# A change to a kernel

A Trainium2 kernel in raw Bass. Each change is traced through the code before it is run; then its result is given, and at the end why.

## The inputs

From the reference program:

~~~python
kernel_name = 'mk_adj_preln_d4_adj_r2_58a23c'
~~~

The reference program's inputs, by name, type and shape:

~~~text
x: float32 [8, 2048, 64]
adj: int32 [2048, 2048]
L0_gnn_W: float32 [64, 64]
L0_gnn_a: float32 [128, 1]
L0_gnn_gamma: float32 [2048]
L0_gnn_beta: float32 [2048]
L1_gnn_Wh: float32 [4, 64, 64]
L1_gnn_bh: float32 [4, 64]
L1_gnn_Wo: float32 [64, 256]
L1_gnn_bo: float32 [64]
L1_gnn_gamma: float32 [64]
L1_gnn_beta: float32 [64]
L2_gnn_weight: float32 [64, 64]
L2_gnn_query: float32 [64, 64]
L2_gnn_key_p: float32 [64, 64]
L3_gnn_W: float32 [64, 64]
L3_gnn_a: float32 [128, 1]
~~~

## The kernel

This version passes the check below. Parts that the changes do not touch are left out, as marked.

~~~python
import concourse.bass as bass
from concourse import mybir
from contextlib import ExitStack
F32 = mybir.dt.float32
BF16 = mybir.dt.bfloat16
I32 = mybir.dt.int32
ALU = mybir.AluOpType
ACT = mybir.ActivationFunctionType
AX = mybir.AxisListType
P = 128
B, N, D = 8, 2048, 64
NT = N // P
E = B * D
HEADS = 4
# ... lines 15 to 38 stand in the diff
    for u, un in enumerate(UNITS):
# ... lines 40 to 43 left out
BATCHES = gather_batches()
BATCH_OF = {(u, t, tab): g for g, (u, t, tab, _) in enumerate(BATCHES)}
def gathered_by(g):
# ... lines 47 to 60 stand in the diff
        def sb(name, shape, dt=F32):
            return ctx.enter_context(nc.sbuf_tensor(name, shape, dt))
        def ps(name, shape, dt=F32):
            return ctx.enter_context(nc.psum_tensor(name, shape, dt))
        def sem(name):
            return ctx.enter_context(nc.semaphore(name))
        XH = sb("XH", [P, 2 * NT * E])
        X = XH[:, 0:NT * E].rearrange("p (t e) -> p t e", t=NT)
        H = XH[:, NT * E:].rearrange("p (t e) -> p t e", t=NT)
        mask = XH[:, :].bitcast(BF16).rearrange("p (t n) -> p t n", t=NT)[:, :, :]
        arena_w = sum(ROWBUF) + CHUNK * E
# ... lines 72 to 79 stand in the diff
        at += 3 * N
        brow = arena[:, at:at + N]
# ... lines 82 to 86 left out
        def take(width, at=[0]):
            at[0] += width
            assert at[0] <= arena_w
            return arena[:, at[0] - width:at[0]]
        far_out = take(NT * E).rearrange("p (t e) -> p t e", t=NT)
        far_rows = [take(NT * RW) for _ in range(3)]
        far_pairs = [take(NT * 2).rearrange("p (t c) -> p t c", c=2) for _ in range(2)]
# ... lines 94 to 105 stand in the diff
        wload = ot[:, :, :].rearrange("p s e -> p (s e)")
        ones = own[:, 0, 0:P]
        abc = own[:, 1, 0:4 * D].rearrange("p (l o) -> p l o", l=2)
        wtmp = own[:, 2, 0:D]
        turned = aux[:, 1, 64:64 + 3 * P].rearrange("p (i c) -> p i c", i=3)
# ... lines 111 to 117 stand in the diff
        sd = sb("sd", [P, NT * B])
        bn = sb("bn", [P, 2, 16])
        ln = sb("ln", [P, 4, 4 * B])
        epsc = sb("epsc", [P, 1])
# ... lines 122 to 133 left out
        node = SI[:, :, 2 + 2 * NL:].bitcast(I32)
# ... lines 135 to 140 stand in the diff
        w_in = sem("w_in")
        iota_made = sem("iota_made")
        ident_made = sem("ident_made")
# ... lines 144 to 155 left out
        w_turned = sem("w_turned")
# ... lines 157 to 163 stand in the diff
        h_turned = sem("h_turned")
# ... lines 165 to 174 stand in the diff
        exped = sem("exped")
        attended = sem("attended")
# ... lines 177 to 180 left out
        z_turned = sem("z_turned")
# ... lines 182 to 202 left out
        dve_done_far = [sem(f"dve_done_far{u}") for u in range(len(UNITS))]
# ... lines 204 to 216 stand in the diff
            queries = un["keys"] if un["own"] is None else un["own"]
# ... lines 218 to 224 stand in the diff
                    sp.wait_ge(far_bias_made, NT * (B * u + b) + t + 1)
                    sp.dma_start(far_adj, ADJ[:, bass.ds(t, 1), :].rearrange("p o n -> p (o n)"))\
                      .then_inc(far_adj_loaded, 16)
        @block.sync
        def _(sp):
# ... lines 230 to 243 left out
            sp.dma_start(SI[:, :, :], XSV[:, :, E:]).then_inc(x_loaded, 16)
            for t in range(0, NT, 4):
                sp.dma_start(X[:, t:t + 4, :], XSV[:, t:t + 4, 0:E]).then_inc(x_loaded, 16)
            def load_own(u, t):
                o = OWN_OF[u, t]
# ... lines 249 to 285 stand in the diff
            pool.memset(ident[:, :], 0.0).then_inc(ident_made, 1)
            pool.memset(ones[:, :], 1.0).then_inc(ident_made, 1)
            pool.wait_ge(ident_made, 2)
            pool.affine_select(out=ident[:, :], in_=ident[:, :], compare_op=ALU.not_equal, fill=1.0, base=0,
                               pattern=[[-1, P]], channel_multiplier=1).then_inc(ident_made, 1)
# ... lines 291 to 293 left out
            for t in range(NT):
                pool.indirect_dma_start(out=xs, out_offset=bass.IndirectOffsetOnAxis(ap=ranki[:, t:t + 1], axis=0),
                                        in_=XR[:, t, :], in_offset=None).then_inc(scattered, 16)
# ... lines 297 to 308 stand in the diff
                pool.wait_ge(x_final, t + 1)
# ... lines 310 to 315 left out
            pool.wait_ge(flag_made, 1)
# ... lines 317 to 323 stand in the diff
                            pool.wait_ge(h2_stored, 16 * NT)
# ... lines 325 to 334 left out
        def _(act):
# ... lines 336 to 338 left out
            for i in range(2):
# ... lines 340 to 344 left out
                act.dma_start(wload[0:D, 8 * D:16 * D].rearrange("p (h i d) -> p h i d", h=HEADS, i=2)[:, :, i, :],
                              L1_Wo.rearrange("o (h d) -> o h d", h=HEADS)).then_inc(w_in, 16)
                act.dma_start(wload[D:P, (8 + i) * D:(9 + i) * D], L3_W).then_inc(w_in, 16)
                act.dma_start(turned[0:HEADS, 2, i * D:(i + 1) * D], L1_bh).then_inc(w_in, 16)
            act.dma_start(turned[0:NT, 0, :], L0_gamma.rearrange("(t p) -> t p", p=P)).then_inc(w_in, 16)
            act.dma_start(turned[0:NT, 1, :], L0_beta.rearrange("(t p) -> t p", p=P)).then_inc(w_in, 16)
            act.dma_start(abc[:, 0, :], L0_a.rearrange("a o -> (a o)").partition_broadcast(P)).then_inc(w_in, 16)
# ... lines 352 to 377 stand in the diff
                    act.activation(bn[:, (i - 1) % 2, 8:9], bn[:, (i - 1) % 2, 7:8], ACT.Sqrt,
                                   bias=epsc[:, 0:1]).then_inc(bn_rooted, 1)
                if u == 0 and 2 <= i <= NT + 1:
                    t = i - 2
                    act.wait_ge(elu_in, t + 1)
                    act.activation(aux[:, t % 2, :], aux[:, t % 2, :], ACT.Exp).then_inc(elu_exped, 1)
                if 1 <= u <= HEADS and 1 <= i <= NT:
                    h, n = u - 1, NT * (u - 1) + i - 1
                    act.wait_ge(z_turned, n + 1)
                    if n >= 2:
                        act.wait_ge(wo_made, n - 1)
                    act.activation(hT[:, n % 2, :], tps[n % 2][:, :], ACT.Identity,
                                   bias=bh[:, h:h + 1]).then_inc(zT_made, 1)
                if u == 5 and 1 <= i <= NT:
                    t = i - 1
                    act.wait_ge(z_centred, t + 1)
                    act.activation(aux[:, t % 2, :], ot[:, (5 * NT + t) % NOT, :], ACT.Square).then_inc(z_squared, 1)
                if u == 5 and 2 <= i <= NT + 1:
                    t = i - 2
                    act.wait_ge(z_var, t + 1)
                    act.activation(ln[:, 3, (t % 2) * B:(t % 2 + 1) * B], ln[:, 2, (t % 2) * B:(t % 2 + 1) * B],
                                   ACT.Sqrt, bias=epsc[:, 0:1], scale=1.0 / D).then_inc(z_rooted, 1)
            def attend_far(u):
                kw = 2 if UNITS[u]["add"] else D
                with act.Fori(0, B) as b:
                    act.wait_ge(far_kT_made, B * u + b + 1)
                    with act.Fori(0, NT) as t:
                        n = NT * (B * u + b) + t
                        act.wait_ge(far_scored, n + 1)
                        act.activation(far_q[0:kw, :], far_qT[0:kw, bass.ds(t * P, P)], ACT.Copy).then_inc(far_q_made, 1)
# ... lines 408 to 428 stand in the diff
            pe.wait_ge(w_in, W_LOADS)
# ... lines 430 to 436 left out
            pe.transpose(wps[1][:, 2 * NT:2 * NT + HEADS], turned[0:HEADS, 2, :], ident[0:HEADS, 0:HEADS])
# ... lines 438 to 462 stand in the diff
                        mm = pe.transpose(tps[n % 2][:, q * P:(q + 1) * P],
                                          ot[:, (NT + n) % NOT, q * P:(q + 1) * P], ident[:, :])
                    mm.then_inc(z_turned, 1)
                if 1 <= u <= HEADS and 2 <= i <= NT + 1:
                    n = NT * (u - 1) + i - 2
                    pe.wait_ge(zT_leaky, n + 1)
                    if n >= 2:
                        pe.wait_ge(wo_used, n - 1)
                    for q in range(4):
                        mm = pe.matmul(wps[n % 2][:, q * P:(q + 1) * P], hT[:, n % 2, q * P:(q + 1) * P],
                                       WoB[:, u - 1, :, :].rearrange("p i c -> p (i c)"),
                                       start=True, stop=True)
                    mm.then_inc(wo_made, 1)
            def attend_far(u):
# ... lines 477 to 481 left out
                with pe.Fori(0, B) as b:
# ... lines 483 to 489 left out
                    with pe.Fori(0, NT) as t:
# ... lines 491 to 497 left out
                        for c in range(NT):
                            mm = pe.transpose(pps[c // 4][:, (c % 4) * P:(c % 4 + 1) * P],
                                              far_e[:, c * P:(c + 1) * P], ident[:, :])
                        mm.then_inc(far_p_turned, 1)
                        pe.wait_ge(far_pT_made, n + 1)
                        for c in range(NT):
                            mm = pe.matmul(tps[0][:, 0:D], far_pT[:, c * P:(c + 1) * P], values[:, c, 0:D],
# ... lines 505 to 527 stand in the diff
            def run(ins):
                part[1] += 1
                ins.then_inc(dve_done[part[0]], 1)
                dve.wait_ge(dve_done[part[0]], part[1])
            def tell(ins, to, value):
                ins.then_inc(to, 1)
                dve.wait_ge(to, value)
# ... lines 535 to 537 left out
            allbad, badflag = small[:, 15, 0:1], small[:, 14, 0:1]
# ... lines 539 to 546 stand in the diff
            dve.wait_ge(w_in, W_LOADS)
# ... lines 548 to 615 left out
            def bd(ap):
# ... lines 617 to 663 stand in the diff
                    dve.wait_ge(own_loaded[o % NOWN], 16 * (o // NOWN + 1))
# ... lines 665 to 667 left out
                rows = rowbuf[g % NRB][:, 0:K * w * B]
# ... lines 669 to 672 left out
                else:
                    chunks = -(-K // CHUNK)
                    for c in range(chunks):
# ... lines 676 to 678 left out
                        last = k + n == K and un["own"] is not None
                        ins = dve.tensor_tensor(pr.rearrange("p (k e) -> p k e", k=n),
                                                rows.rearrange("p (k e) -> p k e", k=K)[:, k:k + n, :],
                                                mine.unsqueeze(1).to_broadcast([P, n, E]), ALU.mult)
                        if last:
# ... lines 684 to 692 stand in the diff
                    run(dve.scalar_tensor_tensor(S2, S, un["slope"], S, ALU.mult, ALU.max))
# ... lines 694 to 696 left out
                run(dve.scalar_tensor_tensor(S, S2, un["factor"], mb, ALU.mult, ALU.add))
# ... lines 698 to 723 stand in the diff
                    t = i - 2
# ... lines 725 to 751 left out
            def finish1(i):
                def feature(r):
                    return rows64[:, r, :].unsqueeze(1).to_broadcast([P, B, D])
                if 1 <= i <= NT:
# ... lines 756 to 762 stand in the diff
                    tell(dve.tensor_tensor(bd(o), bd(o), over_d(m, B), ALU.subtract), z_centred, t + 1)
# ... lines 764 to 778 left out
            def finish(u, i):
                if u == 0:
# ... lines 781 to 810 stand in the diff
                keys, queries = (far_rows[i][:, 0:NT * w].rearrange("p (t c) -> p t c", t=NT) for i in (0, 2))
# ... lines 812 to 814 left out
                with dve.Fori(0, B) as b:
                    m = B * u + b
                    at = [0]
                    def chain(ins, before):
                        at[0] += 1
                        ins.then_inc(done, 1)
                        dve.wait_ge(done, before + at[0])
# ... lines 822 to 838 left out
                    with dve.Fori(0, NT) as t:
                        n = NT * m + t
                        at[0] = 0
                        before = b * (ops_b + NT * ops_t) + ops_b + t * ops_t
                        dve.wait_ge(far_adj_loaded, 16 * (n + 1))
                        dve.tensor_scalar(far_bias, far_adj, 0.0, NEG, ALU.is_le, ALU.mult).then_inc(far_bias_made, 1)
# ... lines 845 to 851 stand in the diff
                        if un["slope"] is not None:
                            chain(dve.scalar_tensor_tensor(far_e, far_e, un["slope"], far_e, ALU.mult, ALU.max), before)
                        chain(dve.scalar_tensor_tensor(far_e, far_e, un["factor"], far_bias, ALU.mult, ALU.add), before)
                        chain(dve.tensor_reduce(far_sum[:, 1:2], far_e, AX.X, ALU.max), before)
                        dve.tensor_scalar(far_sum[:, 2:3], far_sum[:, 1:2], -1.0, None, ALU.mult).then_inc(far_masked, 1)
# ... lines 857 to 861 left out
                        ins.then_inc(far_pT_made, 1)
                        dve.wait_ge(far_summed, n + 2)
                        chain(dve.reciprocal(far_sum[:, 1:2], far_sum[:, 0:1]), before)
                        to = far_out[:, bass.ds(t, 1), bass.ds(b * D, D)].rearrange("p o d -> p (o d)")
# ... lines 866 to 889 stand in the diff
W_LOADS = 16 * (2 * (4 + 2 + 3) + 2 + 2 + 3)
# ... lines 891 to 908 left out
~~~

## The check

Each version is built for the chip and then run in the instruction-level simulator with its race detector on. The run must end, and the outputs must be finite and agree with the reference within bounds. A version can fail by a data race, a semaphore race, a deadlock, NaN or inf, wrong values, a read of memory that it has not written, or a refusal by the build. The simulator fills memory that was never written with NaN and refuses most reads of bytes that still belong to an earlier tile.

## Change 1, to the kernel above

~~~diff
--- before.py
+++ after.py
@@ -15,24 +15,25 @@
 EPS = 1e-5
 NEG = -9e15
 DK = float(N) ** 0.5
-SLOTS = [15, 8, 7, 7, 6, 6, 6, 5, 5, 5, 4, 4, 4, 3, 3, 2]
+SLOTS = [14, 8, 7, 7, 6, 6, 6, 5, 5, 5, 4, 4, 4, 3, 3, 2]
 NL = 16
 RW = D + 2
 XS = E + 2 + 2 * NL + 1
+H2 = -1
 UNITS = ([dict(layer=0, keys=0, values=0, own=0, w=RW, slope=0.2, factor=1.0 / DK, add=True)]
-         + [dict(layer=1, keys=1 + h, values=1 + h, own=1 + h, w=D, slope=None, factor=1.0, add=False)
+         + [dict(layer=1, keys=h, values=h, own=h, w=D, slope=None, factor=1.0, add=False)
             for h in range(HEADS)]
-         + [dict(layer=1, keys=5, values=5, own=None, w=D, slope=None, factor=1.0, add=False)]
-         + [dict(layer=2, keys=6, values=7, own=8, w=D, slope=0.01, factor=1.0, add=False)]
-         + [dict(layer=3, keys=9, values=9, own=9, w=RW, slope=0.2, factor=1.0, add=True)])
-NTAB = 10
-TABW = [RW] + [D] * 8 + [RW]
-PROJ = [([0], RW), ([1, 2, 3, 4], D), ([6, 7, 8], D), ([9], RW)]
+         + [dict(layer=1, keys=H2, values=H2, own=None, w=D, slope=None, factor=1.0, add=False)]
+         + [dict(layer=2, keys=0, values=1, own=2, w=D, slope=0.01, factor=1.0, add=False)]
+         + [dict(layer=3, keys=0, values=0, own=0, w=RW, slope=0.2, factor=1.0, add=True)])
+PROJ = [(1, RW), (HEADS, D), (3, D), (1, RW)]
 BRANCHES = [[0], [1, 2, 3, 4, 5], [6], [7]]
 ROWBUF = [SLOTS[0] * RW * B, SLOTS[0] * E, SLOTS[1] * E, SLOTS[1] * E]
 NRB = len(ROWBUF)
-CHUNK = 7
+CHUNK = 5
+NST = 3
 NOWN = 3
+NSC = 3
 NOT = 3
 def gather_batches():
     out = []
@@ -47,14 +48,24 @@
     return 16 * sum(BATCHES[i][3] for i in range(g % NRB, g + 1, NRB))
 OWNS = [(u, t) for u, un in enumerate(UNITS) for t in range(NT) if un["own"] is not None]
 OWN_OF = {ut: o for o, ut in enumerate(OWNS)}
-def stored_by(layer, parity):
-    return 16 * (NT // 2) * sum(len(PROJ[l][0]) for l in range(layer + 1))
+def stored_by(layer, slot):
+    return 16 * len(range(slot, 4 * NT * (layer + 1), NST))
+def last_used(g):
+    u, t, tab, _ = BATCHES[g - NRB]
+    return tab != UNITS[u]["values"], NT * u + t
+def act_slots(t):
+    return SLOTS[t] // 2
+LAG = {0: 3, HEADS + 1: 3, HEADS + 2: 1}
+PREP = 5
+def steps(u):
+    return NT + (LAG[u] + PREP - 1 if u in LAG else 3)
 def program(nc, x, adj, L0_W, L0_a, L0_gamma, L0_beta, L1_Wh, L1_bh, L1_Wo, L1_bo, L1_gamma, L1_beta,
             L2_weight, L2_query, L2_key, L3_W, L3_a, out):
     xs = nc.dram_tensor("xs", (N, XS), F32, kind="Internal").ap()
     keyd = nc.dram_tensor("keyd", (N,), F32, kind="Internal").ap()
     rankd = nc.dram_tensor("rankd", (N,), F32, kind="Internal").ap()
-    tabs = [nc.dram_tensor(f"tab{i}", (N, B * TABW[i]), F32, kind="Internal").ap() for i in range(NTAB)]
+    tabs = [nc.dram_tensor(f"tab{l}", (PROJ[l][0] * N, B * PROJ[l][1]), F32, kind="Internal").ap() for l in range(4)]
+    h2_table = nc.dram_tensor("h2_table", (N, E), F32, kind="Internal").ap()
     out_rows = out.rearrange("b n d -> (b n) d")
     ctx = ExitStack()
     with ctx:
@@ -72,8 +83,8 @@
         arena = sb("arena", [P, arena_w])
         rowbuf = [arena[:, sum(ROWBUF[:i]):sum(ROWBUF[:i + 1])] for i in range(NRB)]
         prod = arena[:, sum(ROWBUF):sum(ROWBUF) + CHUNK * E]
-        stage = arena[:, 0:2 * 4 * E].rearrange("p (s e) -> p s e", s=2)
-        sq = arena[:, 8 * E:16 * E].rearrange("p (s e) -> p s e", s=2)
+        stage = sb("stage", [P, NST, E])
+        sq = sb("sq", [P, E])
         XR = arena[:, 0:NT * XS].rearrange("p (t e) -> p t e", t=NT)
         at = NT * XS
         adjt = arena[:, at:at + 3 * N].bitcast(I32).rearrange("p (s n) -> p s n", s=3)
@@ -94,12 +105,12 @@
         far_kT, far_qT, far_e, far_pT, far_bias = (take(N) for _ in range(5))
         far_adj = take(N).bitcast(I32)
         far_q = take(P)
+        other = take(P)
         own = sb("own", [P, NOWN, RW * B])
         ot = sb("ot", [P, NOT, E])
         aux = sb("aux", [P, 2, E])
         hT = sb("hT", [P, 2, E])
         ident = sb("ident", [P, P])
-        other = sb("other", [P, P])
         WB = [sb("WB0", [P, 1, 2, RW]), sb("WB1", [P, HEADS, 2, D]), sb("WB2", [P, 3, 2, D]),
               sb("WB3", [P, 1, 2, RW])]
         WoB = sb("WoB", [P, HEADS, 2, D])
@@ -111,7 +122,7 @@
         bh = sb("bh", [P, HEADS])
         rows64 = sb("rows64", [P, 3, D])
         SI = sb("SI", [P, NT, XS - E])
-        sc = sb("sc", [P, 2, SLOTS[0] * B])
+        sc = sb("sc", [P, NSC, SLOTS[0] * B])
         sc2 = sb("sc2", [P, SLOTS[0] * B])
         mx = sb("mx", [P, 2, B])
         stats = sb("stats", [P, 4, NT * B])
@@ -135,6 +146,7 @@
         tps = [ps(f"tps{i}", [P, 512]) for i in range(2)]
         pps = [ps(f"pps{i}", [P, 512]) for i in range(4)]
         wps = [ps(f"wps{i}", [P, 512]) for i in range(2)]
+        sums = pps[2:4]
         adj_loaded = [sem(f"adj_loaded{i}") for i in range(3)]
         adj_used = sem("adj_used")
         x_in = sem("x_in")
@@ -157,7 +169,6 @@
         w_built = sem("w_built")
         centred = sem("centred")
         squared = sem("squared")
-        squares_used = sem("squares_used")
         var_made = sem("var_made")
         sd_made = sem("sd_made")
         h_made = sem("h_made")
@@ -165,10 +176,15 @@
         hT_made = sem("hT_made")
         projected = sem("projected")
         staged = sem("staged")
-        stage_stored = [sem(f"stage_stored{i}") for i in range(2)]
+        stage_stored = [sem(f"stage_stored{i}") for i in range(NST)]
         h2_stored = sem("h2_stored")
         gathered = [sem(f"gathered{i}") for i in range(NRB)]
-        rows_used = [sem(f"rows_used{i}") for i in range(NRB)]
+        keys_used = sem("keys_used")
+        normed = sem("normed")
+        weighed = sem("weighed")
+        act_weighed = sem("act_weighed")
+        summed = sem("summed")
+        sum_used = sem("sum_used")
         own_loaded = [sem(f"own_loaded{i}") for i in range(NOWN)]
         own_used = sem("own_used")
         scored = sem("scored")
@@ -204,13 +220,17 @@
         x_final = sem("x_final")
         out_stored = sem("out_stored")
         dve_done = {k: sem(f"dve_done_{k}") for k in
-                    ["order", "prep0", "prep1", "prep2", "prep3", "near0", "near1", "near2", "near3",
+                    ["order", "prep", "near0", "near1", "near2", "near3",
                      "end0", "end1", "end2", "end3"]}
         block = ctx.enter_context(nc.Block())
         ADJ = adj.rearrange("(t p) n -> p t n", p=P)
+        def table(u, tab):
+            if tab == H2:
+                return h2_table
+            return tabs[UNITS[u]["layer"]][tab * N:(tab + 1) * N, :]
         def store_h2(sp, t):
             sp.wait_ge(wo_used, NT * (HEADS - 1) + t + 1)
-            sp.dma_start(tabs[5][t * P:(t + 1) * P, :], H[:, t, :]).then_inc(h2_stored, 16)
+            sp.dma_start(h2_table[t * P:(t + 1) * P, :], H[:, t, :]).then_inc(h2_stored, 16)
         def load_far(sp, u):
             un = UNITS[u]
             w = un["w"]
@@ -218,7 +238,7 @@
             with sp.Fori(0, B) as b:
                 sp.wait_ge(far_summed, NT * (B * u + b) + 1)
                 for to, tab in zip(far_rows, (un["keys"], un["values"], queries)):
-                    rows = tabs[tab].rearrange("(t p) (b c) -> p t b c", p=P, b=B)
+                    rows = table(u, tab).rearrange("(t p) (b c) -> p t b c", p=P, b=B)
                     sp.dma_start(to[:, 0:NT * w].rearrange("p (t c) -> p t c", t=NT).unsqueeze(2),
                                  rows[:, :, bass.ds(b, 1), :]).then_inc(far_loaded, 16)
                 with sp.Fori(0, NT) as t:
@@ -249,37 +269,51 @@
                 w = UNITS[u]["w"] * B
                 if o >= NOWN:
                     sp.wait_ge(own_used, o - NOWN + 1)
+                tab = UNITS[u]["own"]
                 sp.dma_start(own[:, o % NOWN, 0:w],
-                             tabs[UNITS[u]["own"]][t * P:(t + 1) * P, :]).then_inc(own_loaded[o % NOWN], 16)
+                             table(u, tab)[t * P:(t + 1) * P, :])\
+                  .then_inc(own_loaded[o % NOWN], 16)
+            def store(layer, t):
+                ng, w = PROJ[layer]
+                for q in range(4):
+                    m = 4 * (NT * layer + t) + q
+                    to = tabs[layer][0:ng * N, :].rearrange("(g t p) e -> t p g e", g=ng, p=P)
+                    sp.wait_ge(staged, m + 1)
+                    sp.dma_start(to[t, :, :, 2 * q * w:2 * (q + 1) * w],
+                                 stage[:, m % NST, 0:2 * ng * w].rearrange("p (g c) -> p g c", g=ng))\
+                      .then_inc(stage_stored[m % NST], 16)
+            def all_stored(layer):
+                for i in range(NST):
+                    sp.wait_ge(stage_stored[i], stored_by(layer, i))
             sp.wait_ge(flag_made, 1)
             far = sp.value_load(flag[0:1, 0:1], min_val=0, max_val=1)
+            for t in range(NT):
+                store(0, t)
             for layer in range(4):
-                tables, w = PROJ[layer]
-                for t in range(NT):
-                    sp.wait_ge(staged, 4 * (NT * layer + t + 1))
-                    for g, tab in enumerate(tables):
-                        sp.dma_start(tabs[tab][t * P:(t + 1) * P, :],
-                                     stage[:, t % 2, g * B * w:(g + 1) * B * w]).then_inc(stage_stored[t % 2], 16)
-                for i in range(2):
-                    sp.wait_ge(stage_stored[i], stored_by(layer, i))
+                all_stored(layer)
                 with sp.If(far == 0):
                     for u in BRANCHES[layer]:
-                        if UNITS[u]["own"] is not None:
-                            for t in range(NT):
-                                load_own(u, t)
-                                if u == HEADS and t >= 3:
-                                    store_h2(sp, t - 3)
-                        if u == HEADS:
-                            for t in range(NT - 3, NT):
-                                store_h2(sp, t)
+                        has_own = UNITS[u]["own"] is not None
+                        if has_own:
+                            load_own(u, 0)
+                            load_own(u, 1)
+                        for i in range(steps(u) + 1):
+                            if has_own and i + 2 < NT:
+                                load_own(u, i + 2)
+                            if u == HEADS and 4 <= i < NT + 4:
+                                store_h2(sp, i - 4)
+                            if u in LAG and 0 <= i - LAG[u] - 5 < NT:
+                                store(layer + 1, i - LAG[u] - 5)
                 with sp.Else():
                     for u in BRANCHES[layer]:
                         if UNITS[u]["own"] is None:
                             sp.wait_ge(h2_stored, 16 * NT)
                         load_far(sp, u)
-                        if u == HEADS:
-                            for t in range(NT):
-                                store_h2(sp, t)
+                        for i in range(steps(u)):
+                            if u == HEADS and 3 <= i < NT + 3:
+                                store_h2(sp, i - 3)
+                            if u in LAG and 0 <= i - LAG[u] - 4 < NT:
+                                store(layer + 1, i - LAG[u] - 4)
             sp.wait_ge(out_stored, 16 * B * NT)
         @block.gpsimd
         def _(pool):
@@ -297,12 +331,18 @@
             def gather(u, t):
                 for tab in dict.fromkeys([UNITS[u]["keys"], UNITS[u]["values"]]):
                     g = BATCH_OF[u, t, tab]
-                    w = TABW[tab] * B
+                    w = UNITS[u]["w"] * B
                     if g >= NRB:
-                        pool.wait_ge(rows_used[g % NRB], g // NRB)
+                        scores_only, j = last_used(g)
+                        if scores_only:
+                            pool.wait_ge(keys_used, j - NT * (HEADS + 2) + 1)
+                        else:
+                            pool.wait_ge(summed, j + 1)
                     for k in range(SLOTS[t]):
                         pool.indirect_dma_start(
-                            out=rowbuf[g % NRB][:, k * w:(k + 1) * w], out_offset=None, in_=tabs[tab],
+                            out=rowbuf[g % NRB][:, k * w:(k + 1) * w], out_offset=None,
+                            in_=h2_table if tab == H2 else tabs[UNITS[u]["layer"]],
+                            element_offset=0 if tab == H2 else tab * N * w,
                             in_offset=bass.IndirectOffsetOnAxis(ap=gidx[:, t, k:k + 1], axis=0)
                         ).then_inc(gathered[g % NRB], 16)
             def put_out(t):
@@ -317,7 +357,7 @@
             far = pool.value_load(flag[0:1, 0:1], min_val=0, max_val=1)
             with pool.If(far == 0):
                 for layer in range(4):
-                    for i in range(2):
+                    for i in range(NST):
                         pool.wait_ge(stage_stored[i], stored_by(layer, i))
                     for u in BRANCHES[layer]:
                         if UNITS[u]["own"] is None:
@@ -352,26 +392,55 @@
             act.dma_start(abc[:, 1, :], L3_a.rearrange("a o -> (a o)").partition_broadcast(P)).then_inc(w_in, 16)
             for i, v in enumerate([L1_bo, L1_gamma, L1_beta]):
                 act.dma_start(rows64[:, i, :], v.partition_broadcast(P)).then_inc(w_in, 16)
-            def prep(layer):
-                for g in range(4):
-                    act.wait_ge(centred, 4 * layer + g + 1)
-                    if g >= 2:
-                        act.wait_ge(squares_used, 4 * layer + g - 1)
-                    act.activation(sq[:, g % 2, :], H[:, 4 * g:4 * g + 4, :].rearrange("p t e -> p (t e)"),
-                                   ACT.Square).then_inc(squared, 1)
-                act.wait_ge(var_made, layer + 1)
-                act.activation(sd[:, :], stats[:, 2, :], ACT.Sqrt, bias=epsc[:, 0:1], scale=1.0 / D)\
-                   .then_inc(sd_made, 1)
-                for t in range(NT):
-                    n = NT * layer + t
+            def prepare(layer, s):
+                if 0 <= s < NT:
+                    n = NT * layer + s
+                    act.wait_ge(centred, n + 1)
+                    if n >= 1:
+                        act.wait_ge(var_made, n)
+                    act.activation(sq[:, :], H[:, s, :], ACT.Square).then_inc(squared, 1)
+                if 0 <= s - 1 < NT:
+                    n, v = NT * layer + s - 1, slice(B * (s - 1), B * s)
+                    act.wait_ge(var_made, n + 1)
+                    act.activation(sd[:, v], stats[:, 2, v], ACT.Sqrt, bias=epsc[:, 0:1], scale=1.0 / D)\
+                       .then_inc(sd_made, 1)
+                if 0 <= s - 3 < NT:
+                    n = NT * layer + s - 3
                     act.wait_ge(h_turned, n + 1)
-                    if n >= 2:
-                        act.wait_ge(projected, 4 * (n - 1))
-                    act.activation(hT[:, t % 2, :], tps[t % 2][:, :], ACT.Copy).then_inc(hT_made, 1)
+                    act.activation(hT[:, n % 2, :], tps[n % 2][:, :], ACT.Copy).then_inc(hT_made, 1)
+                if 0 <= s - 4 < NT:
+                    ng, w = PROJ[layer]
+                    for q in range(4):
+                        m = 4 * (NT * layer + s - 4) + q
+                        act.wait_ge(projected, m + 1)
+                        if m >= NST:
+                            act.wait_ge(stage_stored[m % NST], 16 * (m // NST))
+                        act.activation(stage[:, m % NST, 0:2 * ng * w], pps[m % 2][:, 0:2 * ng * w],
+                                       ACT.Copy).then_inc(staged, 1)
             def exp(j):
                 act.wait_ge(scored, j + 1)
                 w = SLOTS[j % NT] * B
-                act.activation(sc[:, j % 2, 0:w], sc[:, j % 2, 0:w], ACT.Exp).then_inc(exped, 1)
+                act.activation(sc[:, j % NSC, 0:w], sc[:, j % NSC, 0:w], ACT.Exp).then_inc(exped, 1)
+            def weigh(u, t):
+                un, j, K, w = UNITS[u], NT * u + t, SLOTS[t], UNITS[u]["w"]
+                g = BATCH_OF[u, t, un["values"]]
+                rows = rowbuf[g % NRB][:, 0:K * w * B].rearrange("p (k b c) -> p k b c", k=K, b=B)
+                act.wait_ge(normed, j + 1)
+                act.wait_ge(gathered[g % NRB], gathered_by(g))
+                for k in range(K - act_slots(t), K):
+                    for b in range(B):
+                        v = rows[:, k, b, 0:D]
+                        ins = act.activation(v, v, ACT.Copy, scale=sc[:, j % NSC, k * B + b:k * B + b + 1])
+                ins.then_inc(act_weighed, 1)
+            def take_out(u, t):
+                j = NT * u + t
+                act.wait_ge(summed, j + 1)
+                m = NT * (u - 1) + t
+                if u == 0 and t >= NOT:
+                    act.wait_ge(centred, NT + t - NOT + 1)
+                if u > 0 and m >= NOT:
+                    act.wait_ge(z_turned, m - NOT + 1)
+                act.activation(ot[:, j % NOT, :], sums[j % 2][:, :], ACT.Copy).then_inc(attended, 1)
             def finish(u, i):
                 if u == 0 and 1 <= i <= NT:
                     act.wait_ge(bn_made, i)
@@ -408,21 +477,30 @@
                         act.wait_ge(far_masked, n + 1)
                         act.activation(far_e, far_e, ACT.Exp, bias=far_sum[:, 2:3],
                                        accum_out=far_sum[:, 0:1]).then_inc(far_exped, 1)
+            for s in range(NT + PREP - 1):
+                prepare(0, s)
             act.wait_ge(flag_made, 1)
             far = act.value_load(flag[0:1, 0:1], min_val=0, max_val=1)
             for layer in range(4):
-                prep(layer)
                 with act.If(far == 0):
                     for u in BRANCHES[layer]:
-                        for i in range(NT + 3):
+                        for i in range(steps(u) + 1):
                             if i < NT:
                                 exp(u * NT + i)
-                            finish(u, i)
+                            if 1 <= i <= NT:
+                                weigh(u, i - 1)
+                            if u <= HEADS and 2 <= i <= NT + 1:
+                                take_out(u, i - 2)
+                            finish(u, i - 1)
+                            if u in LAG:
+                                prepare(layer + 1, i - 1 - LAG[u])
                 with act.Else():
                     for u in BRANCHES[layer]:
                         attend_far(u)
-                        for i in range(NT + 3):
+                        for i in range(steps(u)):
                             finish(u, i)
+                            if u in LAG:
+                                prepare(layer + 1, i - LAG[u])
         @block.tensor
         def _(pe):
             pe.wait_ge(ident_made, 3)
@@ -438,25 +516,46 @@
             pe.transpose(tps[0][:, 2 * P:2 * P + D], wload[D:P, 8 * D:10 * D], ident[D:P, D:P]).then_inc(w_turned, 1)
             pe.wait_ge(bad_made, 1)
             pe.matmul(wps[0][:, 0:1], ones[:, :], small[:, 15, 0:1], start=True, stop=True).then_inc(bad_summed, 1)
-            def turn(n, t, layer):
-                pe.wait_ge(h_made, 4 * layer + t // 4 + 1)
-                if n >= 2:
-                    pe.wait_ge(hT_made, n - 1)
-                for q in range(4):
-                    mm = pe.transpose(tps[t % 2][:, q * P:(q + 1) * P], H[:, t, q * P:(q + 1) * P], ident[:, :])
-                mm.then_inc(h_turned, 1)
-            def project(n, t, layer):
-                wb = WB[layer][:, :, :, :].rearrange("p g i c -> p (g i c)")
-                pe.wait_ge(hT_made, n + 1)
-                for q in range(4):
-                    if 4 * n + q >= 4:
-                        pe.wait_ge(staged, 4 * n + q - 3)
-                    pe.matmul(pps[q][:, 0:wb.shape[1]], hT[:, t % 2, q * P:(q + 1) * P], wb,
-                              start=True, stop=True).then_inc(projected, 1)
+            def prepare(layer, s):
+                if 0 <= s - 2 < NT:
+                    n = NT * layer + s - 2
+                    pe.wait_ge(h_made, n + 1)
+                    if n >= 2:
+                        pe.wait_ge(hT_made, n - 1)
+                    for q in range(4):
+                        mm = pe.transpose(tps[n % 2][:, q * P:(q + 1) * P], H[:, s - 2, q * P:(q + 1) * P], ident[:, :])
+                    mm.then_inc(h_turned, 1)
+                if 0 <= s - 3 < NT:
+                    n = NT * layer + s - 3
+                    wb = WB[layer][:, :, :, :].rearrange("p g i c -> p (g i c)")
+                    pe.wait_ge(hT_made, n + 1)
+                    for q in range(4):
+                        m = 4 * n + q
+                        if m >= 2:
+                            pe.wait_ge(staged, m - 1)
+                        pe.matmul(pps[m % 2][:, 0:wb.shape[1]], hT[:, n % 2, q * P:(q + 1) * P], wb,
+                                  start=True, stop=True).then_inc(projected, 1)
+            def add_up(u, t):
+                j, K, w = NT * u + t, SLOTS[t], UNITS[u]["w"]
+                g = BATCH_OF[u, t, UNITS[u]["values"]]
+                rows = rowbuf[g % NRB][:, 0:K * w * B].rearrange("p (k b c) -> p k b c", k=K, b=B)
+                before = j - 2
+                if 0 <= before < NT * (HEADS + 1):
+                    pe.wait_ge(attended, before + 1)
+                elif 0 <= before < NT * (HEADS + 3):
+                    pe.wait_ge(sum_used, before - NT * (HEADS + 1) + 1)
+                elif before >= 0:
+                    pe.wait_ge(x_final, before - NT * (HEADS + 3) + 1)
+                pe.wait_ge(weighed, j + 1)
+                pe.wait_ge(act_weighed, j + 1)
+                to = sums[j % 2][:, :].rearrange("p (b d) -> p b d", b=B)
+                for k in range(K):
+                    mm = pe.matmul(to, ident[:, :], rows[:, k, :, 0:D], start=(k == 0), stop=(k == K - 1))
+                mm.then_inc(summed, 1)
             def finish(u, i):
                 if 1 <= u <= HEADS and 1 <= i <= NT:
                     n = NT * (u - 1) + i - 1
-                    pe.wait_ge(attended, n + 1)
+                    pe.wait_ge(attended, NT + n + 1)
                     if n >= 2:
                         pe.wait_ge(zT_made, n - 1)
                     for q in range(4):
@@ -505,23 +604,26 @@
                                            start=(c == 0), stop=(c == NT - 1))
                         mm.then_inc(far_summed, 1)
             pe.wait_ge(w_built, 1)
+            for i in range(NT + PREP - 1):
+                prepare(0, i)
             pe.wait_ge(flag_made, 1)
             far = pe.value_load(flag[0:1, 0:1], min_val=0, max_val=1)
             for layer in range(4):
-                for t in range(NT + 1):
-                    if t < NT:
-                        turn(NT * layer + t, t, layer)
-                    if t >= 1:
-                        project(NT * layer + t - 1, t - 1, layer)
                 with pe.If(far == 0):
                     for u in BRANCHES[layer]:
-                        for i in range(NT + 3):
-                            finish(u, i)
+                        for i in range(steps(u) + 1):
+                            if 1 <= i <= NT:
+                                add_up(u, i - 1)
+                            finish(u, i - 1)
+                            if u in LAG:
+                                prepare(layer + 1, i - 1 - LAG[u])
                 with pe.Else():
                     for u in BRANCHES[layer]:
                         attend_far(u)
-                        for i in range(NT + 3):
+                        for i in range(steps(u)):
                             finish(u, i)
+                            if u in LAG:
+                                prepare(layer + 1, i - LAG[u])
         @block.vector
         def _(dve):
             part = ["order", 0]
@@ -539,8 +641,6 @@
             run(dve.memset(epsc[:, :], EPS))
             for s in (far_summed, far_bias_made, far_scored):
                 tell(dve.memset(far_sum[:, :], 0.0), s, 1)
-            dve.wait_ge(ident_made, 3)
-            run(dve.tensor_scalar(other[:, :], ident[:, :], -1.0, 1.0, ALU.mult, ALU.add))
             for w in (*WB, WoB):
                 run(dve.memset(w[:, :, :, :], 0.0))
             dve.wait_ge(ident_made, 3)
@@ -617,47 +717,31 @@
                 return ap.rearrange("p (b d) -> p b d", d=D)
             def over_d(ap, n):
                 return ap.unsqueeze(2).to_broadcast([P, n, D])
-            def prep(layer):
-                part[:] = [f"prep{layer}", 0]
-                def sum_squares(g):
-                    dve.wait_ge(squared, 4 * layer + g + 1)
-                    s = stats[:, 2, 4 * B * g:4 * B * (g + 1)]
-                    tell(dve.tensor_reduce(s, bd(sq[:, g % 2, :]), AX.X, ALU.add), squares_used, 4 * layer + g + 1)
-                for g in range(4):
-                    xg = X[:, 4 * g:4 * g + 4, :].rearrange("p t e -> p (t e)")
-                    hg = H[:, 4 * g:4 * g + 4, :].rearrange("p t e -> p (t e)")
-                    s, m = (stats[:, i, 4 * B * g:4 * B * (g + 1)] for i in range(2))
-                    run(dve.tensor_reduce(s, bd(xg), AX.X, ALU.add))
-                    run(dve.tensor_scalar(m, s, 1.0 / D, None, ALU.mult))
-                    tell(dve.tensor_tensor(bd(hg), bd(xg), over_d(m, 4 * B), ALU.subtract), centred, 4 * layer + g + 1)
-                    if g >= 1:
-                        sum_squares(g - 1)
-                sum_squares(3)
-                tell(dve.memset(mx[:, 0, 0:1], 0.0), var_made, layer + 1)
-                dve.wait_ge(sd_made, layer + 1)
-                run(dve.reciprocal(stats[:, 3, :], sd[:, :]))
-                for g in range(4):
-                    hg = H[:, 4 * g:4 * g + 4, :].rearrange("p t e -> p (t e)")
-                    tell(dve.scalar_tensor_tensor(bd(hg), bd(hg), 0.0, over_d(stats[:, 3, 4 * B * g:4 * B * (g + 1)], 4 * B),
-                                                  ALU.max, ALU.mult), h_made, 4 * layer + g + 1)
-                tables, w = PROJ[layer]
-                ng = len(tables)
-                for t in range(NT):
-                    n = NT * layer + t
-                    before = 16 * sum(len(PROJ[l][0]) for l in range(layer)) * (NT // 2) + 16 * ng * (t // 2)
-                    if before:
-                        dve.wait_ge(stage_stored[t % 2], before)
-                    for q in range(4):
-                        dve.wait_ge(projected, 4 * n + q + 1)
-                        to = stage[:, t % 2, 0:ng * B * w].rearrange("p (g c) -> p g c", g=ng)[:, :, 2 * q * w:2 * (q + 1) * w]
-                        tell(dve.tensor_copy(to, pps[q][:, 0:2 * ng * w].rearrange("p (g c) -> p g c", g=ng)),
-                             staged, 4 * n + q + 1)
+            def prepare(layer, s):
+                if 0 <= s < NT:
+                    n, v = NT * layer + s, slice(B * s, B * (s + 1))
+                    run(dve.tensor_reduce(stats[:, 0, v], bd(X[:, s, :]), AX.X, ALU.add))
+                    run(dve.tensor_scalar(stats[:, 1, v], stats[:, 0, v], 1.0 / D, None, ALU.mult))
+                    tell(dve.tensor_tensor(bd(H[:, s, :]), bd(X[:, s, :]), over_d(stats[:, 1, v], B), ALU.subtract),
+                         centred, n + 1)
+                if 0 <= s - 1 < NT:
+                    n, v = NT * layer + s - 1, slice(B * (s - 1), B * s)
+                    dve.wait_ge(squared, n + 1)
+                    tell(dve.tensor_reduce(stats[:, 2, v], bd(sq[:, :]), AX.X, ALU.add), var_made, n + 1)
+                if 0 <= s - 2 < NT:
+                    t, n, v = s - 2, NT * layer + s - 2, slice(B * (s - 2), B * (s - 1))
+                    dve.wait_ge(sd_made, n + 1)
+                    run(dve.reciprocal(stats[:, 3, v], sd[:, v]))
+                    tell(dve.scalar_tensor_tensor(bd(H[:, t, :]), bd(H[:, t, :]), 0.0, over_d(stats[:, 3, v], B),
+                                                  ALU.max, ALU.mult), h_made, n + 1)
             def score(u, t):
                 un, j, K = UNITS[u], NT * u + t, SLOTS[t]
                 g = BATCH_OF[u, t, un["keys"]]
                 w = un["w"]
-                S = sc[:, j % 2, 0:K * B].rearrange("p (k b) -> p k b", k=K)
+                S = sc[:, j % NSC, 0:K * B].rearrange("p (k b) -> p k b", k=K)
                 S2 = sc2[:, 0:K * B].rearrange("p (k b) -> p k b", k=K)
+                if j >= NSC:
+                    dve.wait_ge(act_weighed, j - NSC + 1)
                 dve.wait_ge(gathered[g % NRB], gathered_by(g))
                 if un["own"] is not None:
                     o = OWN_OF[u, t]
@@ -684,9 +768,9 @@
                             tell(ins, own_used, o + 1)
                         else:
                             run(ins)
-                        ins = dve.tensor_reduce(sc[:, j % 2, k * B:(k + n) * B], bd(pr), AX.X, ALU.add)
+                        ins = dve.tensor_reduce(sc[:, j % NSC, k * B:(k + n) * B], bd(pr), AX.X, ALU.add)
                         if k + n == K and un["keys"] != un["values"]:
-                            tell(ins, rows_used[g % NRB], g // NRB + 1)
+                            tell(ins, keys_used, t + 1)
                         else:
                             run(ins)
                 if un["slope"] is not None:
@@ -698,26 +782,34 @@
                 run(dve.tensor_reduce(mx[:, 0, :], S.rearrange("p k b -> p b k"), AX.X, ALU.max))
                 tell(dve.tensor_tensor(S, S, mx[:, 0, :].unsqueeze(1).to_broadcast([P, K, B]), ALU.subtract),
                      scored, j + 1)
-            def attend(u, t, last):
-                un, j, K = UNITS[u], NT * u + t, SLOTS[t]
+            def attend(u, t):
+                un, j, K, w = UNITS[u], NT * u + t, SLOTS[t], UNITS[u]["w"]
                 g = BATCH_OF[u, t, un["values"]]
-                w = un["w"]
-                S = sc[:, j % 2, 0:K * B].rearrange("p (k b) -> p k b", k=K)
+                S = sc[:, j % NSC, 0:K * B].rearrange("p (k b) -> p k b", k=K)
                 dve.wait_ge(exped, j + 1)
                 run(dve.tensor_reduce(mx[:, 1, :], S.rearrange("p k b -> p b k"), AX.X, ALU.add))
                 run(dve.reciprocal(mx[:, 1, :], mx[:, 1, :]))
-                run(dve.tensor_tensor(S, S, mx[:, 1, :].unsqueeze(1).to_broadcast([P, K, B]), ALU.mult))
+                tell(dve.tensor_tensor(S, S, mx[:, 1, :].unsqueeze(1).to_broadcast([P, K, B]), ALU.mult),
+                     normed, j + 1)
                 if un["keys"] != un["values"]:
                     dve.wait_ge(gathered[g % NRB], gathered_by(g))
-                v = rowbuf[g % NRB][:, 0:K * w * B].rearrange("p (k b c) -> p k b c", k=K, b=B)[:, :, :, 0:D]
-                pk = S.unsqueeze(3).to_broadcast([P, K, B, D])
-                run(dve.tensor_tensor(v, v, pk, ALU.mult))
-                o = ot[:, j % NOT, :]
-                last(dve.tensor_reduce(bd(o), v.rearrange("p k b d -> p b d k"), AX.X, ALU.add), o)
+                n = K - act_slots(t)
+                v = rowbuf[g % NRB][:, 0:n * w * B].rearrange("p (k b c) -> p k b c", k=n, b=B)[:, :, :, 0:D]
+                tell(dve.tensor_tensor(v, v, S[:, 0:n, :].unsqueeze(3).to_broadcast([P, n, B, D]), ALU.mult),
+                     weighed, j + 1)
+            near = [True]
+            def output(u, t):
+                j = NT * u + t
+                if u <= HEADS:
+                    dve.wait_ge(attended, j + 1)
+                elif near[0]:
+                    dve.wait_ge(summed, j + 1)
+                    return sums[j % 2][:, :]
+                return ot[:, j % NOT, :]
             def finish0(i):
                 if 1 <= i <= NT:
                     t = i - 1
-                    o, b = ot[:, t % NOT, :], bn[:, t % 2, :]
+                    o, b = output(0, t), bn[:, t % 2, :]
                     run(dve.bn_stats(b[:, 0:6], o))
                     tell(dve.bn_aggr(b[:, 6:8], b[:, 0:6]), bn_made, t + 1)
                 if 2 <= i <= NT + 1:
@@ -756,7 +848,7 @@
                     t = i - 1
                     o = ot[:, (5 * NT + t) % NOT, :]
                     m = ln[:, 0, 0:B]
-                    run(dve.tensor_tensor(bd(o), bd(o), feature(0), ALU.add))
+                    tell(dve.tensor_tensor(bd(o), bd(output(HEADS + 1, t)), feature(0), ALU.add), sum_used, t + 1)
                     run(dve.scalar_tensor_tensor(o, o, 0.2, o, ALU.mult, ALU.max))
                     run(dve.tensor_reduce(m, bd(o), AX.X, ALU.add))
                     run(dve.tensor_scalar(m, m, 1.0 / D, None, ALU.mult))
@@ -781,30 +873,24 @@
                     finish0(i)
                 elif u <= HEADS:
                     finish_head(u, i)
-                elif u == 5:
+                elif u == HEADS + 1:
                     finish1(i)
                 elif 1 <= i <= NT:
                     t = i - 1
-                    o = ot[:, (NT * u + t) % NOT, :]
-                    if u == 6:
-                        run(dve.tensor_tensor(X[:, t, :], o, X[:, t, :], ALU.add))
+                    o = output(u, t)
+                    if u == HEADS + 2:
+                        tell(dve.tensor_tensor(X[:, t, :], o, X[:, t, :], ALU.add), sum_used, NT + t + 1)
                     else:
                         tell(dve.scalar_tensor_tensor(X[:, t, :], o, 0.0, X[:, t, :], ALU.max, ALU.add), x_final, t + 1)
             def attend_near(u):
-                for i in range(NT + 3):
+                for i in range(steps(u) + 1):
                     if i < NT:
                         score(u, i)
                     if 1 <= i <= NT:
-                        g = BATCH_OF[u, i - 1, UNITS[u]["values"]]
-                        ot_free(u, i - 1)
-                        attend(u, i - 1, lambda ins, o: tell(ins, rows_used[g % NRB], g // NRB + 1))
-                        if 1 <= u <= HEADS:
-                            tell(dve.memset(mx[:, 0, 0:1], 0.0), attended, NT * (u - 1) + i)
-                    finish(u, i)
-            def ot_free(u, t):
-                m = NT * (u - 1) + t
-                if 1 <= u <= HEADS and m >= NOT:
-                    dve.wait_ge(z_turned, m - NOT + 1)
+                        attend(u, i - 1)
+                    finish(u, i - 1)
+                    if u in LAG:
+                        prepare(UNITS[u]["layer"] + 1, i - 1 - LAG[u])
             def attend_far(u):
                 un = UNITS[u]
                 w, kw = un["w"], 2 if un["add"] else D
@@ -845,7 +931,7 @@
                         dve.wait_ge(far_bias_made, n + 2)
                         if un["layer"] in (1, 2):
                             block_ = far_bias[:, bass.ds(t * P, P)]
-                            chain(dve.scalar_tensor_tensor(block_, other[:, :], 1.0, block_, ALU.mult, ALU.mult), before)
+                            chain(dve.scalar_tensor_tensor(block_, other, 1.0, block_, ALU.mult, ALU.mult), before)
                         dve.wait_ge(far_scored, n + 2)
                         for q in range(4):
                             chain(dve.tensor_copy(far_e[:, q * 512:(q + 1) * 512], pps[q][:, :]), before)
@@ -866,24 +952,33 @@
                         chain(dve.tensor_scalar(to, tps[0][:, 0:D], far_sum[:, 1:2], None, ALU.mult), before)
                         assert at[0] == ops_t
             def finish_far(u):
-                for i in range(NT + 3):
+                for i in range(steps(u)):
                     if 1 <= i <= NT:
-                        ot_free(u, i - 1)
+                        m = NT * (u - 1) + i - 1
+                        if 1 <= u <= HEADS and m >= NOT:
+                            dve.wait_ge(z_turned, m - NOT + 1)
                         ins = dve.tensor_copy(ot[:, (NT * u + i - 1) % NOT, :], far_out[:, i - 1, :])
-                        if 1 <= u <= HEADS:
-                            tell(ins, attended, NT * (u - 1) + i)
+                        if u <= HEADS:
+                            tell(ins, attended, NT * u + i)
                         else:
                             run(ins)
                     finish(u, i)
+                    if u in LAG:
+                        prepare(UNITS[u]["layer"] + 1, i - LAG[u])
+            part[:] = ["prep", 0]
+            for i in range(NT + PREP - 1):
+                prepare(0, i)
             far = dve.value_load(flag[0:1, 0:1], min_val=0, max_val=1)
             for layer in range(4):
-                prep(layer)
                 with dve.If(far == 0):
                     part[:] = [f"near{layer}", 0]
+                    near[0] = True
                     for u in BRANCHES[layer]:
                         attend_near(u)
                 with dve.Else():
                     part[:] = [f"end{layer}", 0]
+                    near[0] = False
+                    run(dve.tensor_scalar(other, ident[:, :], -1.0, 1.0, ALU.mult, ALU.add))
                     for u in BRANCHES[layer]:
                         attend_far(u)
                         finish_far(u)
~~~

### Trace

1. Hunks in order.
- Constants: SLOTS[0] 15→14, CHUNK 7→5, NST=NSC=3; one table per layer plus `h2_table`; helpers `stored_by`, `last_used`, `act_slots`, `LAG`, `steps`.
- Memory: `stage` and `sq` leave the arena, `other` enters it, `sc` gets three slots, `sums = pps[2:4]`.
- Semaphores: `rows_used` and `squares_used` go; `keys_used`, `normed`, `weighed`, `act_weighed`, `summed`, `sum_used` come.
- SP: `store`, `all_stored`, new loop. Pool: offset gather, new slot waits.
- ACT: `prepare`, `weigh`, `take_out`. PE: `prepare`, `add_up`.
- DVE: `prepare`, `output`, shorter `attend`; `finish` runs a step later.

2. Space. Per partition: stage +6144 B, sq +2048, sc +384, sc2 −32, other −512; arena −2112 −2048 −4096. Net −224 B. Arena width is 7392+7168+4096+4096+2560 = 25312 words. The printed `take` calls sum to 8192+3168+64+10240+2048+128+128 = 23968, under the assert. `XR`, `adjt` and `brow` end at 8752+6144+2048 = 16944; lines 82-86 are left out. PSUM stays at eight banks.

3. Do batches still fit their slots? With t-ordered batches (lines 40-43 are left out): u=0 t=0 needs 14·528 = 7392 in slot 0, exact; t=1 needs 4224 of 7168; t=2 and t=3 need 3696 of 4096. u=6 t=0 values need 7168 in slot 1, exact; t=1 needs 4096, exact. They fit.

4. Table addressing. `store` views rows as (g t p), so table g begins at row g·N; `element_offset` is tab·N·w with w = 8·UNITS width, the same row length. Query loads use `tab * N:(tab + 1) * N`. Heads fill 4·128 = 512 columns of `pps` and `stage`; layer 2 fills 384. The matmul's (g i c) order matches `"p (g c)"`. Addresses agree.

5. Stage ring. Tile m=0,1,2 are staged freely; m=3 waits `stage_stored[0] >= 16`; m=63 waits slot 0 at 16·21 = 336. `stored_by(0,0)` = 16·22 = 352, covering m=0..63 in steps of 3. A slot is restaged only after its full previous store, so increments on one semaphore never overlap, and a full 16 means landed data.

6. Can the projection lock up? PE m=4n+2 waits `staged` for m−2, which ACT stages one step later than PE projects. For u=0, PE stuck at step i−1 in q=2 needs ACT step i. That step first needs `scored(i)`, `normed(i-1)`, `summed(i-2)`, `bn_made`, `centred`, `h_turned`. `add_up(u, i - 1)` precedes `prepare` in PE step i−1, giving `summed(i-2)`. PE's transposes for s−2 precede its projections for s−3, giving `h_turned`. DVE step i's `prepare` needs squared(s−1) and sd_made(s−2), both from ACT step i−1. SP's `store(layer + 1, i - LAG[u] - 5)` equals ACT's s−4 with s=i−1−LAG, and the query load for i+2 precedes it. The chain closes; last trip i=23 handles s=19, tile 15. For u=6, i=21 gives s=19 too.

7. Layer 0 start. ACT m=3 waits on SP, and SP waits `flag_made`; DVE's ordering part precedes its `prepare(0, i)`, and PE issues `bad_summed` before it. The printed lines show no cycle; the flag's own lines are left out.

8. `sq` is single. ACT step s waits `var_made` n before overwriting; DVE signals `centred(s)` before waiting for squared(s−1). No mutual wait. `hT[n % 2]` is rewritten at s=n+3; at s−1 ACT waited projected for n−2. `tps` reuse waits `hT_made, n - 1`. Entering the heads, PE has already waited hT_made for tile 31, and ACT has waited for every projection.

9. H and X. In u=0, finish stage t=i'−3 writes X, then `prepare` takes s=i'−3; u=6 uses lag 1 for t=i'−1. In u=4, H also supplies the h2 table. The store of H ends before pool passes `h2_stored`, hence before DVE sees gathered rows. If the left-out `mine` is H[:, t], score(i) reads tile i while prepare writes tile i−4, already scored.

10. Row slots. In a keys==values unit the old contents are released by `summed`, after DVE and ACT weighed them. Key-only batches occur only in u=6; `j - NT * (HEADS + 2) + 1` equals t+1, matching `tell(ins, keys_used, t + 1)`. ACT waits `gathered` itself before `weigh`; the next gather into that slot needs this tile's sum, so the waits stay unambiguous.

11. Weights. DVE takes slots 0..n−1, ACT the remaining K//2. K=2 gives one each, so `ins` exists. `normed` follows score, so no raw key row is overwritten early. Does `sc` reuse race with ACT's scale pointers? Score j waits `act_weighed, j - NSC + 1`, which is j−3 complete; ACT's queue is strict FIFO and the last activation carries the increment. That closes it. The Trainium skill allows a [128,1] pointer scale to an ACTIVATE.

12. Sum banks. j=0,1 open freely; j=2 waits attended 1; j=82 waits sum_used 1 for before=80; j=114 waits x_final 1 for before=112. Each event follows the reader's finish. Output is 8·64 = 512 fp32, one bank; start is set at k=0, stop at k=K−1, with two groups in two different banks. The Trainium skill states a colliding bank as an error only when two engines touch the same one; projection stays in pps[0:2] and sums in pps[2:4]. DVE's final operations each read one PSUM input.

13. `ot`. u=0 t=3 waits centred 17, after finish0 consumed tile 0. Heads wait z_turned m−2. For u=16-tile boundaries, `summed` depends on DVE having started the next unit, hence having finished the old ones. u=5 writes `ot` from DVE after head 4's `wo` results.

Correction to the phrase: the boundary concerns j=16, the first tile of u=1.

14. Heads' h2 store. SP i=4..19 covers tiles 0..15; at i it has already loaded queries to i+2, so DVE step i can run. Pool's `put_out` placement is left out: x_final(t) now needs DVE step t+2, so an interleaved position could matter; this cannot be settled from printed lines.

15. Far path. `other` is written in each Else before use; `attended` counts NT·u+i there also; `near[0]` selects `ot`. SLOTS of 14 merely sends a larger degree there.

16. Weighing. No printed access lacks an order, and the semaphore chains close at first, middle and last trips. The riskiest new access is ACT's in-place weighing of gathered rows beside DVE and PE, closed by `pe.wait_ge(act_weighed, j + 1)` and the `summed` wait before regathering. Remaining doubt lies in left-out lines and the builder's acceptance of the new forms. A pass is expected.

Verdict before the run: it passes the check (chance of passing: 75 in 100).

### Result

The version passed the check.

## Why change 1 passed

A near version failed with a data race:

~~~text
RaceCondition: Single-core race (core 0)
WRITE(sc) without proper synchronization with prior op READ(sc) which is Activation instruction #717, but this WRITE is only synchronized with Activation instructions through #659.
Prior Instruction I-6695 : ACT Activation wait:S[gathered1]>=480 out=[dt.float32@arena_set+9440:[[25312, 128], [1, 64]]] in=[dt.float32@arena_set+9440:[[25312, 128], [1, 64]], 0, dt.float32@sc_set+144:[[224, 128], [1, 1]], 0] func=ActivationFunctionType.Copy 
[cut]
~~~

From that version to this one (the hunks that bear on the fault; 2 others are left out):

~~~diff
--- before.py
+++ after.py
@@ -34,4 +34,5 @@
 NST = 3
 NOWN = 3
+NSC = 3
 NOT = 3
 def gather_batches():
@@ -122,5 +123,5 @@
         rows64 = sb("rows64", [P, 3, D])
         SI = sb("SI", [P, NT, XS - E])
-        sc = sb("sc", [P, 2, SLOTS[0] * B])
+        sc = sb("sc", [P, NSC, SLOTS[0] * B])
         sc2 = sb("sc2", [P, SLOTS[0] * B])
         mx = sb("mx", [P, 2, B])
@@ -430,5 +431,5 @@
                     for b in range(B):
                         v = rows[:, k, b, 0:D]
-                        ins = act.activation(v, v, ACT.Copy, scale=sc[:, j % 2, k * B + b:k * B + b + 1])
+                        ins = act.activation(v, v, ACT.Copy, scale=sc[:, j % NSC, k * B + b:k * B + b + 1])
                 ins.then_inc(act_weighed, 1)
             def take_out(u, t):
@@ -738,6 +739,8 @@
                 g = BATCH_OF[u, t, un["keys"]]
                 w = un["w"]
-                S = sc[:, j % 2, 0:K * B].rearrange("p (k b) -> p k b", k=K)
+                S = sc[:, j % NSC, 0:K * B].rearrange("p (k b) -> p k b", k=K)
                 S2 = sc2[:, 0:K * B].rearrange("p (k b) -> p k b", k=K)
+                if j >= NSC:
+                    dve.wait_ge(act_weighed, j - NSC + 1)
                 dve.wait_ge(gathered[g % NRB], gathered_by(g))
                 if un["own"] is not None:
@@ -766,5 +769,5 @@
                         else:
                             run(ins)
-                        ins = dve.tensor_reduce(sc[:, j % 2, k * B:(k + n) * B], bd(pr), AX.X, ALU.add)
+                        ins = dve.tensor_reduce(sc[:, j % NSC, k * B:(k + n) * B], bd(pr), AX.X, ALU.add)
                         if k + n == K and un["keys"] != un["values"]:
                             tell(ins, keys_used, t + 1)
~~~

The easiest break is the reuse of `sc`. `weigh` makes ACT read the weights as pointer scales, `scale=sc[:, j % NSC, k * B + b:k * B + b + 1]`, long after `exped`. The DVE's older waits do not cover those reads. Two lines keep `score` from overwriting them: `if j >= NSC:` and `dve.wait_ge(act_weighed, j - NSC + 1)`. Before tile j is scored, tile j−3, the previous owner of its slot, is fully weighed. ACT is strict FIFO by the Trainium skill, and the increment sits on the tile's last activation.

The near version had two slots, `j % 2`, and no such wait. Its message gives a row of 224 words, 2·14·8. The read at `arena_set+9440` is 7392 + 4·512 and `sc_set+144` is 112 + 4·8, both in elements; with `S[gathered1]>=480` this is j=17, k=4, b=0, ACT's first product of that tile. The printed part of the message does not name the write's instruction; likely it is the `tensor_reduce` of `score` for j=19, ordered only through ACT #659, before #717.

In the kernel before the change ACT touched `sc` only in `exp`, and DVE's `dve.wait_ge(exped, j + 1)` protected it. The deciding rule comes from the message: the write must be synchronised with the earlier read. Three slots without the wait: not run.

On a chip. No chip run of this version is shown, and a pass in the simulator leaves that open.

The trace in hindsight. The forecast was right. Step 11 decided it: it asked whether `sc` reuse races with ACT's scale pointers and closed it with `act_weighed, j - NSC + 1`, the wait the near version lacked. Step 16 ranked the in-place row weighing as riskier, but step 11 had closed the real place.

Step 12 is too narrow in saying that a bank collision needs two engines: two unordered TensorE writes from different row tiles of one tiling mode into one bank and quadrant also raise it. The matmuls of `prepare` and `add_up` use all 128 rows, so neither turns on it. The recounts hold: −224 B net, 25312 arena words (also in the message), 336 and 352 in step 5, and 82 and 114 in step 12.

Step 14 left `put_out` open and step 7 the flag's lines; the pass closes both for the simulator's runs only. Step 3's batch order, step 9's `mine` and step 15's remark on larger degrees rest on left-out lines.

To carry over. When work that reads a rotating buffer moves to another engine, check that the next writer of each slot waits on that new reader's last instruction or on something ordered after it, since waits on an earlier use of the slot by the same engine do not cover it.
